# A change to a kernel

A Trainium2 kernel in Tile for eight cores. Each change is traced through the code before it is run; then its result is given, and at the end why.

## The inputs

From the reference program:

~~~python
kernel_name = 'mk_flamingo_gated_d2_seqx_r8_106057'
~~~

The reference program's inputs, by name, type and shape, before any split over the cores:

~~~text
x: bfloat16 [4, 256, 128]
ctx_768: bfloat16 [4, 512, 96]
g_xattn: bfloat16 [2]
g_ffn: bfloat16 [2]
L0_xattn_Wq: bfloat16 [128, 128]
L0_xattn_bq: bfloat16 [128]
L0_xattn_Wk: bfloat16 [96, 128]
L0_xattn_bk: bfloat16 [128]
L0_xattn_Wv: bfloat16 [96, 128]
L0_xattn_bv: bfloat16 [128]
L0_ffn_w_gate: bfloat16 [352, 128]
L0_ffn_w_up: bfloat16 [352, 128]
L0_ffn_w_down: bfloat16 [128, 352]
L1_xattn_Wq: bfloat16 [128, 128]
L1_xattn_bq: bfloat16 [128]
L1_xattn_Wk: bfloat16 [96, 128]
L1_xattn_bk: bfloat16 [128]
L1_xattn_Wv: bfloat16 [96, 128]
L1_xattn_bv: bfloat16 [128]
L1_xattn_W1: bfloat16 [128, 256]
L1_xattn_b1: bfloat16 [256]
L1_xattn_W2: bfloat16 [256, 128]
L1_xattn_b2: bfloat16 [128]
L1_ffn_Wr: bfloat16 [128, 8]
L1_ffn_W1: bfloat16 [8, 128, 512]
L1_ffn_b1: bfloat16 [8, 512]
L1_ffn_W2: bfloat16 [8, 512, 128]
L1_ffn_b2: bfloat16 [8, 128]
~~~

## The kernel

This version passes the check below.

~~~python
import numpy as np
import concourse.tile as tile
from concourse import bass, mybir
F32 = mybir.dt.float32
BF16 = mybir.dt.bfloat16
I32 = mybir.dt.int32
U32 = mybir.dt.uint32
ALU = mybir.AluOpType
AF = mybir.ActivationFunctionType
AX = mybir.AxisListType
ET = mybir.EngineType
EPS = 1e-5
TIE = 1.0 - 2.0 ** -21
RND = 2.0 ** -22
FLOOR = 6e-12
LIMIT = 60.0
SC0 = 1.0 / np.sqrt(128.0)
SC1 = 1.0 / np.sqrt(8.0)
CORES = ("core_a", "core_b", "hbm")
WARM = {'wk0': 3, 'xna': 2, 'pst2': 0, 'pwt': 0, 'pf': 0, 'at1': 2, 'at2': 0, 'at3': 0, 'at4': 0, 'at7': 0, 'dgr': 1, 'hm': 0, 'start': 20, 'pq': 3, 'pst': 3, 'po': 12, 'pkn': 7, 'xq': 21, 'pgu': 4, 'pht0': 40, 'pht1': 4, 'lnc': 7, 'pq1': 8, 'pt0': 4, 'at0': 14, 'at5': 1, 'at6': 0, 'av': 0, 'on': 4, 'ph1': 3, 'py': 6, 'ptr': 6, 'oh': 5, 'xm': 0, 'lnq': 6}
SPLIT = {'pht0': 1, 'start': 1}
def input_shard_spec():
    return {
        "x": (("core_a", "core_b"), "hbm", None),
        "ctx_768": (("core_a", "core_b"), None, None),
        "L0_ffn_w_gate": (CORES, None),
        "L0_ffn_w_up": (CORES, None),
        "L0_ffn_w_down": (CORES, None),
    }
def kernel(tc, ins, outs):
    nc = tc.nc
    with tc.sbuf_pool(name="sb", bufs=1) as sb, tc.manual_schedule():
        body(tc, nc, ins, outs[0], sb)
def body(tc, nc, ins, out, sb):
    v, s, g, pe, sy = nc.vector, nc.scalar, nc.gpsimd, nc.tensor, nc.sync
    group = [list(range(8))]
    def T(name, shape, dt=F32):
        return sb.tile(shape, dt, name=name)
    psum = []
    pool_ids = iter(range(99))
    def psum_pool(bufs):
        cm = tc.psum_pool(name="ps%d" % next(pool_ids), bufs=bufs, reuse_waits="tile")
        psum.append((cm, cm.__enter__()))
    def psum_close():
        psum.pop()[0].__exit__(None, None, None)
    def bank(name, dt=F32):
        return psum[-1][1].tile([128, 512 if dt == F32 else 1024], dt, name=name, tag="bank")
    def pair(name, pool, bufs=2):
        return pool.tile([128, 2, 512], F32, name=name, tag="pair", bufs=bufs)
    spare_pool = tc.psum_pool(name="spare", bufs=1)
    spare = spare_pool.__enter__().tile([128, 512], F32, name="spare")
    psum_pool(7)
    zeros = T("zeros", [128, 512], BF16)
    v.memset(zeros[:], 0.0)
    def warm(key):
        n = WARM.get(key, 1)
        while n > 0:
            k = min(n, SPLIT.get(key, 4))
            pe.matmul(spare[:, 0:128 * k], zeros[:, 0:128], zeros[:, 0:128 * k], start=True, stop=True)
            n -= k
    warm("start")
    xb = T("xb", [128, 128], BF16)
    sy.dma_start(out=xb[:], in_=ins["x"][0])
    wq0 = T("wq0", [128, 128], BF16)
    s.dma_start(out=wq0[:], in_=ins["L0_xattn_Wq"][:, :])
    ctx = T("ctx", [128, 4, 96], BF16)
    sy.dma_start(out=ctx[:], in_=ins["ctx_768"][0].rearrange("(p c) k -> p c k", c=4))
    wk0 = T("wk0", [96, 128], BF16)
    g.dma_start(out=wk0[:], in_=ins["L0_xattn_Wk"][:, :])
    bq0 = T("bq0", [128, 1], BF16)
    sy.dma_start(out=bq0[:], in_=ins["L0_xattn_bq"][:].unsqueeze(1))
    wv0 = T("wv0", [97, 128], BF16)
    sy.dma_start(out=wv0[0:96, :], in_=ins["L0_xattn_Wv"][:, :])
    sy.dma_start(out=wv0[96:97, :], in_=ins["L0_xattn_bv"][:].unsqueeze(0))
    gts = T("gts", [128, 4], BF16)
    sy.dma_start(out=gts[:, 0:2], in_=ins["g_xattn"][:].unsqueeze(0).broadcast_to([128, 2]))
    ws = T("ws", [120, 176], BF16)
    v.memset(ws[0:88, 128:176], 0.0)
    sy.dma_start(out=ws[0:44, 0:128], in_=ins["L0_ffn_w_gate"][:, :])
    sy.dma_start(out=ws[44:88, 0:128], in_=ins["L0_ffn_w_up"][:, :])
    sy.dma_start(out=ws[88:120, :], in_=ins["L0_ffn_w_down"].rearrange("r (h i) -> (r h) i", h=2))
    wk1 = T("wk1", [96, 128], BF16)
    sy.dma_start(out=wk1[:], in_=ins["L1_xattn_Wk"][:, :])
    wv1 = T("wv1", [97, 128], BF16)
    sy.dma_start(out=wv1[0:96, :], in_=ins["L1_xattn_Wv"][:, :])
    sy.dma_start(out=wv1[96:97, :], in_=ins["L1_xattn_bv"][:].unsqueeze(0))
    sy.dma_start(out=gts[:, 2:4], in_=ins["g_ffn"][:].unsqueeze(0).broadcast_to([128, 2]))
    wq1 = T("wq1", [128, 128], BF16)
    sy.dma_start(out=wq1[:], in_=ins["L1_xattn_Wq"][:, :])
    cols = T("cols", [128, 3], BF16)
    sy.dma_start(out=cols[:, 0:1], in_=ins["L1_xattn_bq"][:].unsqueeze(1))
    sy.dma_start(out=cols[:, 1:3], in_=ins["L1_xattn_b1"].rearrange("(j p) -> p j", p=128))
    b2b = T("b2b", [128, 128], BF16)
    sy.dma_start(out=b2b[:], in_=ins["L1_xattn_b2"][:].unsqueeze(0).broadcast_to([128, 128]))
    w11 = T("w11", [128, 256], BF16)
    sy.dma_start(out=w11[:], in_=ins["L1_xattn_W1"][:, :])
    w12 = T("w12", [128, 2, 272], BF16)
    sy.dma_start(out=w12[:, :, 0:128], in_=ins["L1_xattn_W2"].rearrange("(j p) d -> p j d", p=128))
    wr = T("wr", [128, 8], BF16)
    sy.dma_start(out=wr[:], in_=ins["L1_ffn_Wr"][:, :])
    mb1 = T("mb1", [128, 512], BF16)
    mb2 = T("mb2", [128, 128], BF16)
    v.memset(mb1[:], 0.0)
    v.memset(mb2[:], 0.0)
    onesf = T("onesf", [128, 128])
    v.memset(onesf[:], 1.0)
    onesb = T("onesb", [128, 128], BF16)
    v.memset(onesb[:], 1.0)
    euler = T("euler", [128, 8])
    v.memset(euler[:], float(np.exp(np.sqrt(128.0))))
    x3c = T("x3c", [128, 129])
    v.memset(x3c[:, 128:129], float(np.sqrt(128 * EPS)))
    junk = T("junk", [128, 8])
    s.activation(junk[:], onesf[:, 0:8], AF.Exp)
    mean1 = T("mean1", [128, 128], BF16)
    v.memset(mean1[:], 1.0 / 128)
    mhalf = T("mhalf", [128, 1])
    v.memset(mhalf[:], -0.5)
    stats = {}
    for nm in "abc":
        st = stats[nm] = T("st" + nm, [128, 9])
        v.memset(st[:, 6:8], 0.0)
        v.memset(st[:, 8:9], 128 * EPS)
    pay = T("pay", [128, 120])
    wall = T("wall", [128, 8, 120])
    def wall_exchange():
        with tc.collective(replica_groups=group, shared_outs=[wall[:]], sems=1) as cc:
            (recv,) = cc.sems
            yield
            cc.remote_dma_broadcast_einops(wall[:], pay[:], remote_sem=recv, repeat="R p f -> S p R f")
            cc.wait_inc(recv, 16, acquire=[wall[:]])
        yield
    wx = wall_exchange()
    next(wx)
    identb = T("identb", [128, 128], BF16)
    g.affine_select(out=identb[:], in_=onesb[:], pattern=[[-1, 128]], compare_op=ALU.is_equal, fill=0.0, base=0, channel_multiplier=1)
    ident = T("ident", [128, 128])
    g.affine_select(out=ident[:], in_=onesf[:], pattern=[[-1, 128]], compare_op=ALU.is_equal, fill=0.0, base=0, channel_multiplier=1)
    ctxT = T("ctxT", [97, 512], BF16)
    v.memset(ctxT[96:97, :], 1.0)
    v0 = T("v0", [128, 4, 130])
    v.memset(v0[:, :, 128:130], 1.0)
    v.memset(pay[64:128, 88:120], 0.0)
    over = T("over", [128, 2], BF16)
    v.memset(over[:], 0.0)
    v1 = T("v1", [128, 4, 16, 9], BF16)
    v.memset(v1[:, :, :, 8:9], 1.0)
    iota8 = T("iota8", [128, 8], U32)
    for e in range(8):
        v.memset(iota8[:, e:e + 1], e)
    ohT = T("ohT", [128, 128], BF16)
    v.memset(ohT[:], 0.0)
    h2s = []
    for h in range(2):
        t = T("h2%d" % h, [128, 11, 17])
        v.memset(t[:, :, 16:17], FLOOR)
        h2s.append(t)
    def ln_stats(xin, nm, tag="", between=None):
        st = stats[nm]
        v.bn_stats(out=st[:, 0:6], in_=xin)
        if between:
            between()
        mv = T("mv" + nm + tag, [128, 2])
        v.bn_aggr(out=mv[:], in_=st[:])
        rstd = T("rstd" + nm + tag, [128, 1])
        g.tensor_tensor(out=rstd[:], in0=mv[:, 1:2], in1=mhalf[:], op=ALU.pow)
        return mv[:, 0:1], rstd[:]
    def transposed(xin, nm, dt=F32, eng=v):
        p = bank("pt" + nm, dt)
        pe.transpose(p[:, 0:128], xin, ident[:] if dt == F32 else identb[:])
        xt = T("xT" + nm, [128, 128], dt)
        (s.copy if eng is s else v.tensor_copy)(xt[:], p[:, 0:128])
        return xt
    def quant(nm, P, src, red, floor=False, rstd=None, dt=F32, eng=v, out=None):
        nb = src.shape[1]
        n = nb * 16
        w3 = lambda t: t.rearrange("p (b k) -> p b k", k=16)
        bc = lambda t: t.unsqueeze(2).broadcast_to([P, nb, 16])
        am = T("am" + nm, [P, nb])
        v.tensor_reduce(out=am[:], in_=red, axis=AX.X, op=ALU.max, apply_absolute_value=True)
        yield "am"
        rc = T("rc" + nm, [P, nb])
        sneg = T("sneg" + nm, [P, nb], dt)
        if floor:
            v.tensor_scalar(out=am[:], in0=am[:], scalar1=FLOOR, scalar2=None, op0=ALU.max)
        v.reciprocal(rc[:], am[:])
        if rstd is None:
            g.tensor_scalar(out=sneg[:], in0=am[:], scalar1=-1.0 / (6 * RND), scalar2=0.0, op0=ALU.mult, op1=ALU.add)
        yield "rc"
        if rstd is not None:
            v.tensor_scalar(out=rc[:], in0=rc[:], scalar1=FLOOR, scalar2=rstd, op0=ALU.mult, op1=ALU.min)
            yield "rcm"
        xn = T("fx" + nm, [P, n])
        v.scalar_tensor_tensor(out=w3(xn[:]), in0=src, scalar=6 * TIE / (1.0 if rstd is None else FLOOR), in1=bc(rc[:]), op0=ALU.mult, op1=ALU.mult)
        xs = T("fs" + nm, [P, n])
        s.mul(xs[:], xn[:], RND)
        yield "fx"
        ex = T("fe" + nm, [P, n])
        v.tensor_scalar(out=ex[:].bitcast(I32), in0=xn[:].bitcast(I32), scalar1=0x7F800000, scalar2=0x400000, op0=ALU.bitwise_and, op1=ALU.bitwise_or)
        if rstd is not None:
            s6 = T("s6" + nm, [P, nb])
            v.tensor_scalar(out=s6[:], in0=am[:], scalar1=rstd, scalar2=FLOOR, op0=ALU.mult, op1=ALU.max)
            g.tensor_scalar(out=sneg[:], in0=s6[:], scalar1=-1.0 / (6 * RND), scalar2=0.0, op0=ALU.mult, op1=ALU.add)
        yield "fe"
        t = T("ft" + nm, [P, n])
        v.scalar_tensor_tensor(out=t[:], in0=ex[:], scalar=1.5, in1=xs[:], op0=ALU.max, op1=ALU.add)
        yield "ft"
        q = T("fq" + nm, [P, n], dt)
        v.scalar_tensor_tensor(out=q[:], in0=ex[:], scalar=1.5, in1=t[:], op0=ALU.max, op1=ALU.subtract)
        yield "fq"
        r = T("fr" + nm, [P, n], dt)[:] if out is None else out
        for e, b in ((eng, slice(0, nb)),) if not isinstance(eng, tuple) else ((eng[0], slice(0, 6)), (eng[1], slice(6, nb))):
            e.tensor_tensor(out=w3(r)[:, b], in0=w3(q[:])[:, b], in1=bc(sneg[:])[:, b], op=ALU.mult)
        yield r
    def until(gen, stop):
        for x in gen:
            if not isinstance(x, str) or x == stop:
                return x
    mean, rstd = ln_stats(xb[:], "a")
    g.dma_start(out=mb1[0:8, :], in_=ins["L1_ffn_b1"][:, :])
    g.dma_start(out=mb2[0:8, :], in_=ins["L1_ffn_b2"][:, :])
    pw = bank("pw", BF16)
    pe.transpose(pw[:, 0:128], wq0[:], identb[:])
    warm("wk0")
    pe.transpose(pw[:, 128:224], wk0[:], identb[0:96, 0:96])
    wqkT = T("wqkT", [128, 224], BF16)
    s.copy(wqkT[:], pw[:, 0:224])
    pct = bank("pct", BF16)
    for c in range(4):
        pe.transpose(pct[0:96, c * 128:(c + 1) * 128], ctx[:, c, :], identb[:])
    pa = bank("pa")
    a0 = T("a0", [128, 96])
    warm("xna")
    xn = T("xna", [128, 128])
    v.tensor_scalar(out=xn[:], in0=xb[:], scalar1=mean, scalar2=rstd, op0=ALU.subtract, op1=ALU.mult)
    v.tensor_copy(ctxT[0:96, :], pct[0:96, 0:512])
    pta = bank("pta")
    pe.transpose(pta[:, 0:128], xn[:], ident[:])
    pe.matmul(pa[:, 0:96], wqkT[:, 0:128], wqkT[:, 128:224], start=True, stop=True)
    xnT = T("xTa", [128, 128])
    v.tensor_copy(xnT[:], pta[:, 0:128])
    s.copy(a0[:], pa[:, 0:96])
    pb = bank("pb")
    pe.matmul(pb[0:96, 0:1], wqkT[:, 128:224], bq0[:], start=True, stop=True)
    bqk = T("bqk", [96, 1])
    s.copy(bqk[:], pb[0:96, 0:1])
    warm("pq")
    hmask = T("hmask", [128, 4])
    v.tensor_reduce(out=hmask[:], in_=identb[:].rearrange("p (j h d) -> p h j d", h=4, d=8), axis=AX.XY, op=ALU.add)
    bones = T("bones", [128, 16], BF16)
    with nc.allow_low_precision(reason="sums of one 1"):
        v.tensor_reduce(out=bones[:], in_=identb[:].rearrange("p (h d) -> p h d", d=8), axis=AX.X, op=ALU.add)
    pq = bank("pq")
    pe.matmul(pq[0:96, 0:128], a0[:], xnT[:], start=True, stop=True)
    qhi = T("qhi", [96, 128], BF16)
    v.tensor_scalar(out=qhi[:], in0=pq[0:96, 0:128], scalar1=bqk[:], scalar2=None, op0=ALU.add)
    qlo = T("qlo", [96, 128], BF16)
    v.scalar_tensor_tensor(out=qlo[:], in0=pq[0:96, 0:128], scalar=bqk[:], in1=qhi[:], op0=ALU.add, op1=ALU.subtract)
    ws3 = ws[:].rearrange("p (b k) -> p b k", k=16)
    qw = quant("w", 120, ws3, ws3, floor=True, eng=g)
    tg = T("tg", [128, 4])
    p0 = T("p0", [128, 512])
    x1 = T("x1", [128, 128])
    x2 = T("x2", [128, 128])
    x2p = T("x2p", [128, 128], BF16)
    wq1c = T("wq1c", [128, 128], BF16)
    mx = T("mx", [128, 1])
    rs0 = T("rs", [128, 1])
    def scores0(safe):
        pst = bank("pst")
        if safe:
            psc = bank("psc")
            pe.matmul(psc[:], qhi[:], ctxT[0:96, :], start=True, stop=False)
            pe.matmul(psc[:], qlo[:], ctxT[0:96, :], start=False, stop=True)
            v.tensor_reduce(out=mx[:], in_=psc[:], axis=AX.X, op=ALU.max)
            dg = T("dg", [128, 128], BF16)
            v.tensor_scalar(out=dg[:], in0=identb[:], scalar1=mx[:], scalar2=-1.0, op0=ALU.mult, op1=ALU.mult)
        for i, q in enumerate((qhi, qlo)):
            if i and not safe:
                warm("pst2")
            for c in range(4):
                pe.matmul(pst[:, c * 128:(c + 1) * 128], ctxT[0:96, c * 128:(c + 1) * 128], q[:], start=(i == 0 and c == 0), stop=(i == 1 and not safe), skip_group_check=True)
        for c in range(4 * safe):
            pe.matmul(pst[:, c * 128:(c + 1) * 128], onesb[:], dg[:], start=False, stop=True, skip_group_check=True)
        for j in range(2):
            s.activation(p0[:, j * 256:(j + 1) * 256], pst[:, j * 256:(j + 1) * 256], AF.Exp, scale=SC0)
    def attend0(safe):
        if not safe:
            warm("po")
        po = bank("po")
        for c in range(4):
            pe.matmul(po[:, 0:130], p0[:, c * 128:(c + 1) * 128], v0[:, c, :], start=(c == 0), stop=(c == 3))
        if not safe:
            rs = rs0
        else:
            rs = T("rss", [128, 1])
        v.reciprocal(rs[:], po[:, 128:129])
        v.scalar_tensor_tensor(out=x1[:], in0=po[:, 0:128], scalar=rs[:], in1=xb[:], op0=ALU.mult, op1=ALU.add)
        return po
    s.activation(tg[:, 0:2], gts[:, 0:2], AF.Tanh)
    pv = bank("pv")
    for c in range(4):
        pe.matmul(pv[:, c * 128:(c + 1) * 128], ctxT[:, c * 128:(c + 1) * 128], wv0[:], start=True, stop=True)
    warm("pst")
    s.activation(v0[:, :, 0:128], pv[:].rearrange("p (c d) -> p c d", c=4), AF.Copy, scale=tg[:, 0:1])
    scores0(False)
    until(qw, "fq")
    po = attend0(False)
    wq = until(qw, None)
    pwt = bank("pwt")
    pe.transpose(pwt[:, 0:120], wq[:, 0:128], ident[0:120, 0:120])
    pe.transpose(pwt[0:88, 120:240], wq[:, 0:88], ident[0:120, 0:120])
    pe.transpose(pwt[0:88, 240:360], wq[:, 88:176], ident[0:120, 0:120])
    s.copy(pay[:, 0:88], pwt[:, 0:88])
    payb = pay[:].bitcast(BF16)
    sent = s.copy(payb[0:88, 176:240].rearrange("p (j r) -> p j r", j=2), pwt[0:88, 120:360].rearrange("p (j r) -> p j r", j=2)[:, :, 88:120])
    warm("pwt")
    stats1 = ln_stats(x1[:], "b", "", lambda: v.tensor_scalar(out=over[:, 0:1], in0=po[:, 128:129], scalar1=rs0[:], scalar2=float(np.exp(LIMIT)), op0=ALU.max, op1=ALU.is_gt))
    next(wx)
    m1 = T("m1", [128, 8, 512], BF16)
    m2 = T("m2", [128, 8, 4, 128], BF16)
    for d in (sy.dma_start(out=m1[:], in_=ins["L1_ffn_W1"].rearrange("e d f -> d e f")),
              sy.dma_start(out=m2[:], in_=ins["L1_ffn_W2"].rearrange("e (p c) d -> p e c d", c=4))):
        tc.add_manual_dep(d.ins, sent.ins.name, mybir.DependencyInfo(mybir.DependencyClass.Sync, mybir.DependencyReason.DATA), reason="leave the DMA engines to the exchange")
    wallb = wall[:].rearrange("p r f -> p (r f)").bitcast(BF16).rearrange("p (r f) -> p r f", r=8)
    km = T("km", [128, 4, 512], BF16)
    ksq = T("ksq", [128, 512], BF16)
    kn = T("kn", [16, 1])
    k1 = T("k1", [128, 512], BF16)
    def masked_keys(h):
        g.tensor_scalar(out=km[:, h, :], in0=k1[:], scalar1=hmask[:, h:h + 1], scalar2=0.0, op0=ALU.mult, op1=ALU.add)
    def context1():
        pk = bank("pk")
        pe.matmul(pk[:], wk1[:], ctxT[0:96, :], start=True, stop=True)
        pv1 = bank("pv1")
        for c in range(4):
            pe.matmul(pv1[:, c * 128:(c + 1) * 128], ctxT[:, c * 128:(c + 1) * 128], wv1[:], start=True, stop=True)
        s.activation(ksq[:], pk[:], AF.Square)
        s.copy(k1[:], pk[:])
        warm("pkn")
        pkn = bank("pkn")
        pe.matmul(pkn[0:16, :], bones[:], ksq[:], start=True, stop=True)
        pwm = bank("pwm")
        pe.matmul(pwm[:, 0:128], mean1[:], wq1[:], start=True, stop=True)
        warm("xq")
        yield
        s.activation(junk[:], onesf[:, 0:8], AF.Silu)
        s.activation(tg[:, 2:4], gts[:, 2:4], AF.Tanh)
        s.copy(v1[:, :, :, 0:8].rearrange("p c h d -> p (c h) d"), pv1[:].rearrange("p (ch d) -> p ch d", d=8))
        masked_keys(0)
        masked_keys(1)
        v.tensor_tensor(out=wq1c[:], in0=wq1[:], in1=pwm[:, 0:128], op=ALU.subtract)
        yield
        s.copy(cols1[:], cols[:])
        v.tensor_reduce(out=kn[:], in_=pkn[0:16, :], axis=AX.X, op=ALU.max)
        g.tensor_copy(wrf[:], wr[:])
        yield
    c1 = context1()
    cols1 = T("cols1", [128, 3])
    wm = T("wm", [128, 2])
    wrf = T("wrf", [128, 8])
    def ffn0(tag=""):
        mean, rstd = stats1 if not tag else ln_stats(x1[:], "b", tag)
        xc = T("xc" + tag, [128, 128])
        v.tensor_scalar(out=xc[:], in0=x1[:], scalar1=mean, scalar2=None, op0=ALU.subtract)
        xc3 = xc[:].rearrange("p (b k) -> p b k", k=16)
        if not tag:
            next(c1)
        xq = T("xq" + tag, [128, 128])
        hs = [xc3] if tag else [xc3[:, 0:4], xc3[:, 4:8]]
        n = 128 // len(hs)
        for _ in zip(*[quant("x%d" % h + tag, 128, x, x, rstd=rstd, out=xq[:, n * h:n * h + n]) for h, x in enumerate(hs)]):
            pass
        if not tag:
            next(c1)
        xqT = transposed(xq[:], "q" + tag)
        if not tag:
            next(c1)
            warm("pgu")
        pgu, sgs, hTs = [], [], []
        def gate_up(h):
            pgu.append([bank("pg%d" % h), bank("pu%d" % h)])
            R = slice(4 * h, 4 * h + 4)
            gate, up = (q[:, 0:176] for q in pgu[h])
            pe.matmul(gate.rearrange("p (r n) -> p r n", r=4), xqT[:], wall[:, R, 0:44], start=True, stop=True)
            pe.matmul(up.rearrange("p (r n) -> p r n", r=4), xqT[:], wall[:, R, 44:88], start=True, stop=True)
            sg = T("sg%d" % h + tag, [128, 176])
            s.activation(sg[:], gate, AF.Silu)
            sgs.append(sg)
        def product(h):
            v.tensor_tensor(out=h2s[h][:, :, 0:16], in0=sgs[h][:].rearrange("p (b k) -> p b k", k=16), in1=pgu[h][1][:, 0:176].rearrange("p (b k) -> p b k", k=16), op=ALU.mult)
        gate_up(0)
        if tag:
            product(0)
        gate_up(1)
        def flip(h, hq):
            hqT = T("hqT%d" % h + tag, [88, 256], BF16)
            for j in range(2):
                pht = bank("pht%d%d" % (h, j), BF16)
                pe.transpose(pht[0:88, 0:128], hq[:, j * 88:(j + 1) * 88], identb[:])
                (s.copy if j == 1 or h == 0 else v.tensor_copy)(hqT[:, j * 128:(j + 1) * 128], pht[0:88, 0:128])
            hTs.append(hqT)
        qs = [quant("h%d" % h + tag, 128, h2s[h][:, :, 0:16], h2s[h][:], dt=BF16, eng=(g, (v, g))[h]) for h in range(2)]
        if not tag:
            product(0)
        next(qs[0])
        product(1)
        next(qs[0])
        next(qs[1])
        next(qs[0])
        next(qs[1])
        next(qs[0])
        next(qs[1])
        next(qs[0])
        next(qs[1])
        next(qs[0])
        hq0 = next(qs[0])
        next(qs[1])
        next(qs[1])
        if not tag:
            warm("pht0")
        flip(0, hq0)
        if not tag:
            warm("pht1")
        hq1 = next(qs[1])
        if not tag:
            masked_keys(2)
            masked_keys(3)
        flip(1, hq1)
        s.activation(junk[:], onesf[:, 0:8], AF.Exp)
        pf = bank("pf")
        if not tag:
            warm("pf")
        for h in range(2):
            for j in range(2):
                w = wallb[0:88, :, 176 + j * 32:208 + j * 32].rearrange("p r (q h) -> p r q h", h=2)[:, :, :, h]
                pe.matmul(pf[:, 0:128].rearrange("p (r q) -> p r q", r=8), hTs[h][:, j * 128:(j + 1) * 128], w, start=(h == 0 and j == 0), stop=(h == 1 and j == 1))
        v.scalar_tensor_tensor(out=x2p[:], in0=pf[:, 0:128], scalar=tg[:, 2:3], in1=xc[:], op0=ALU.mult, op1=ALU.add)
        return pf
    pf = ffn0()
    p1 = T("p1", [128, 16, 512], BF16)
    on = T("on", [128, 128], BF16)
    q1 = T("q1", [128, 128], BF16)
    def queries1(pf, tag=""):
        st = stats["c"]
        v.bn_stats(out=st[:, 0:6], in_=x2p[:])
        mv = T("mvc" + tag, [128, 2])
        v.bn_aggr(out=mv[:], in_=st[:])
        v.scalar_tensor_tensor(out=x2[:], in0=pf[:, 0:128], scalar=tg[:, 2:3], in1=x1[:], op0=ALU.mult, op1=ALU.add)
        rstd = T("rstdc" + tag, [128, 1])
        g.tensor_tensor(out=rstd[:], in0=mv[:, 1:2], in1=mhalf[:], op=ALU.pow)
        if not tag:
            warm("lnc")
        xT = transposed(x2p[:], "c" + tag, BF16, eng=s)
        if not tag:
            warm("lnq")
        pqr = bank("pqr")
        pe.matmul(pqr[:, 0:128], xT[:], wq1c[:], start=True, stop=True)
        qr = T("qr" + tag, [128, 128], BF16)
        s.copy(qr[:], pqr[:, 0:128])
        dg1 = T("dg1" + tag, [128, 128], BF16)
        v.tensor_scalar(out=dg1[:], in0=identb[:], scalar1=rstd[:], scalar2=None, op0=ALU.mult)
        if not tag:
            warm("pq1")
        pq1 = bank("pq1")
        pe.matmul(pq1[:, 0:128], qr[:], dg1[:], start=True, stop=True)
        v.tensor_scalar(out=q1[:], in0=pq1[:, 0:128], scalar1=cols1[:, 0:1], scalar2=None, op0=ALU.add)
    def at(hh):
        return hh if isinstance(hh, int) else bass.ds(hh, 1)
    def scores1(hh, gp, pt=None):
        pt = pair("pt1", pairs) if pt is None else pt
        for c in range(4):
            for i in range(2):
                gi = 2 * gp + i
                r = slice(gi * 32, gi * 32 + 32)
                o = pt[:, i, c * 128:(c + 1) * 128]
                pe.matmul(o, km[r, hh, c * 128:(c + 1) * 128], q1[r, :], start=True, stop=True)
        return pt
    psum_close()
    psum_pool(1)
    pairs = psum[-1][1]
    po1 = pairs.tile([128, 512], F32, name="po1", tag="acc", bufs=1)
    psum_pool(2)
    queries1(pf)
    warm("pt0")
    v1v = v1[:].rearrange("p c (a r) d -> p c a r d", r=4)
    def av(hh, gp):
        for i in range(2):
            a = 2 * gp + i
            k = a * 3 + hh if hh < 3 else a
            o = (po1 if hh < 3 else po3)[:, k * 9:k * 9 + 9]
            for c in range(4):
                pe.matmul(o, p1[:, hh * 4 + a, c * 128:(c + 1) * 128], v1v[:, c, a, hh, :], start=(c == 0), stop=(c == 3))
    def normalized1(k, r, po, on=on):
        n = 3 if k == 0 else 1
        po4 = po.rearrange("p (a r d) -> p a r d", r=n, d=9)
        rc1 = T("rc1%d" % k, [128, 4, n])
        v.reciprocal(rc1[:], po4[:, :, :, 8])
        v.tensor_tensor(out=on[:].rearrange("p (a r d) -> p a r d", r=4, d=8)[:, :, r, :], in0=po4[:, :, :, 0:8], in1=rc1[:].unsqueeze(3).broadcast_to([128, 4, n, 8]), op=ALU.mult)
    x2b = T("x2b", [128, 128])
    x2c = T("x2c", [128, 128])
    x2r = T("x2r", [128, 8])
    def residual1(tag=""):
        v.scalar_tensor_tensor(out=x2b[:], in0=b2b[:], scalar=tg[:, 1:2], in1=x2[:], op0=ALU.mult, op1=ALU.add)
        stx = T("stx" + tag, [128, 6])
        v.bn_stats(out=stx[:], in_=x2b[:])
        mvx = T("mvx" + tag, [128, 2])
        v.bn_aggr(out=mvx[:], in_=stx[:])
        v.tensor_scalar(out=x2c[:], in0=x2b[:], scalar1=mvx[:, 0:1], scalar2=None, op0=ALU.subtract)
        yield
        x2cT = transposed(x2c[:], "x" + tag)
        yield
        pr = bank("pr")
        pe.matmul(pr[:, 0:8], x2cT[:], wrf[:], start=True, stop=True)
        v.tensor_copy(x2r[:], pr[:, 0:8])
        yield
    onTa = T("onTa", [128, 128], BF16)
    v.memset(onTa[:], 0.0)
    w12T = T("w12T", [128, 256], BF16)
    selB = T("selB", [128, 1])
    mbg = {k: T("mb1%s" % k, [128, 512], BF16) for k in ("B", 7)}
    flag = T("flag", [1, 1], I32)
    def safeguard():
        bad = nc.values_load(flag[0:1, 0:1], min_val=0, max_val=256, skip_runtime_bounds_check_because="the flag is only compared with zero")
        with tc.If(bad > 0):
            scores0(True)
            attend0(True)
            queries1(ffn0("s"), "s")
            for _ in residual1("s"):
                pass
            ons = T("ons", [128, 128], BF16)
            with tc.For_i(0, 4, 1) as hh:
                kmh = T("kmh", [128, 512], BF16)
                v.tensor_copy(kmh[:], km[:, bass.ds(hh, 1), :].rearrange("p o k -> p (o k)"))
                v1h = T("v1h", [128, 4, 4, 9], BF16)
                v.tensor_copy(v1h[:], v1v[:, :, :, bass.ds(hh, 1), :].rearrange("p c a o d -> p c a (o d)"))
                for gi in range(4):
                    r = slice(gi * 32, gi * 32 + 32)
                    psx = bank("psx")
                    pe.matmul(psx[:], q1[r, :], kmh[r, :], start=True, stop=True)
                    mt = T("mt%d" % gi, [128, 1])
                    v.tensor_reduce(out=mt[:], in_=psx[:], axis=AX.X, op=ALU.max)
                    v.tensor_scalar(out=mt[:], in0=mt[:], scalar1=-SC1, scalar2=None, op0=ALU.mult)
                    px = T("px%d" % gi, [128, 512], BF16)
                    s.activation(px[:], psx[:], AF.Exp, bias=mt[:], scale=SC1)
                    pxt = bank("pxt", BF16)
                    for c in range(4):
                        pe.transpose(pxt[:, c * 128:(c + 1) * 128], px[:, c * 128:(c + 1) * 128], identb[:])
                    v.tensor_copy(p1[:, gi, :], pxt[:, 0:512])
                    for c in range(4):
                        pe.matmul(po1[:, 108 + gi * 9:117 + gi * 9], p1[:, gi, c * 128:(c + 1) * 128], v1h[:, c, gi, :], start=(c == 0), stop=(c == 3))
                normalized1(2, bass.ds(hh, 1), po1[:, 108:144], ons)
            pons = bank("pons", BF16)
            pe.transpose(pons[:, 0:128], ons[:], identb[:])
            v.tensor_copy(onTa[:], pons[:, 0:128])
            v.memset(po1[:, 0:108], 0.0)
            v.memset(po1[:, 0:108].rearrange("p (k d) -> p k d", d=9)[:, :, 8:9], 1.0)
            v.memset(p1[:, 8:16, :], 1.0)
            v.memset(v1[:, :, :, 0:8], 0.0)
    r1 = residual1()
    steps = [(hh, gp) for hh in range(4) for gp in range(2)]
    pts = {0: scores1(*steps[0])}
    for k, (hh, gp) in enumerate(steps):
        if k < 6:
            pts[k + 1] = scores1(*steps[k + 1])
        if k == 5:
            psum_close()
            psum_pool(1)
            pts[7] = scores1(*steps[7], pt=pair("pt7", psum[-1][1], 1))
        s.activation(p1[:, hh * 4 + 2 * gp:hh * 4 + 2 * gp + 2, :], pts[k][:], AF.Exp, scale=SC1)
        if 1 <= k < 5:
            av(*steps[k - 1])
        if k == 0:
            qsq = T("qsq", [128, 128], BF16)
            g.tensor_tensor(out=qsq[:], in0=q1[:], in1=q1[:], op=ALU.mult)
            v.tensor_reduce(out=selB[:], in_=ident[:, 0:7], axis=AX.X, op=ALU.add)
            v.tensor_reduce(out=wm[:], in_=w12[:, :, 0:128], axis=AX.X, op=ALU.add)
            next(r1)
            v.tensor_scalar(out=wm[:], in0=wm[:], scalar1=1.0 / 128, scalar2=None, op0=ALU.mult)
            v.tensor_tensor(out=w12[:, :, 128:256], in0=w12[:, :, 0:128], in1=wm[:].unsqueeze(2).broadcast_to([128, 2, 128]), op=ALU.subtract)
        if k == 1:
            pqn = bank("pqn")
            pe.matmul(pqn[0:16, 0:128], bones[:], qsq[:], start=True, stop=True)
            qn = T("qn", [16, 1])
            v.tensor_reduce(out=qn[:], in_=pqn[0:16, 0:128], axis=AX.X, op=ALU.max)
            qk = T("qk", [16, 1])
            v.tensor_tensor(out=qk[:], in0=qn[:], in1=kn[:], op=ALU.mult)
            v.tensor_scalar(out=over[0:16, 1:2], in0=qk[:], scalar1=(LIMIT / SC1) ** 2, scalar2=None, op0=ALU.is_gt)
            for key, sel in (("B", selB[:]), (7, ident[:, 7:8])):
                g.tensor_scalar(out=mbg[key][:], in0=mb1[:], scalar1=sel, scalar2=0.0, op0=ALU.mult, op1=ALU.add)
        if k == 2:
            next(r1)
        if k == 3:
            pwt2 = bank("pwt2", BF16)
            for j in range(2):
                pe.transpose(pwt2[:, j * 128:(j + 1) * 128], w12[:, j, 128:256], identb[:])
            v.tensor_copy(w12T[:], pwt2[:, 0:256])
            next(r1)
        if k == 4:
            pov = bank("pov")
            pe.matmul(pov[0:1, 0:1], over[:, 0:1], onesb[:, 0:1], start=True, stop=False)
            pe.matmul(pov[0:1, 0:1], over[:, 1:2], onesb[:, 0:1], start=False, stop=True)
            v.tensor_copy(flag[:], pov[0:1, 0:1])
            pwr = bank("pwr")
            for j in range(2):
                pe.matmul(pwr[:, j * 8:(j + 1) * 8], w12T[:, j * 128:(j + 1) * 128], wr[:], start=True, stop=True)
            pw3 = pwr[:, 0:16].rearrange("p (j e) -> p j e", e=8)
            v.tensor_copy(w12[:, :, 256:264], pw3)
            v.tensor_tensor(out=w12[:, :, 264:272], in0=pw3, in1=w12[:, :, 256:264], op=ALU.subtract)
        warm("at%d" % k)
    psum_close()
    psum_pool(2)
    safeguard()
    po3 = pair("po3", pairs)[:, 0, :]
    av(2, 0)
    av(2, 1)
    normalized1(0, slice(0, 3), po1[:, 0:108])
    warm("av")
    av(3, 0)
    av(3, 1)
    normalized1(1, slice(3, 4), po3[:, 0:36])
    s.activation(junk[:], onesf[:, 0:8], AF.Gelu)
    ph1 = [bank("ph1a"), bank("ph1b")]
    h1 = T("h1", [128, 256], BF16)
    for j in range(2):
        pe.matmul(ph1[j][:, 0:128], w11[:, j * 128:(j + 1) * 128], onTa[:], start=True, stop=False)
    warm("on")
    pto = pairs.tile([128, 1024], BF16, name="pto", tag="acc", bufs=1)
    pe.transpose(pto[:, 0:128], on[:], identb[:])
    onT = T("onT", [128, 128], BF16)
    v.tensor_copy(onT[:], pto[:, 0:128])
    warm("ph1")
    for j in range(2):
        pe.matmul(ph1[j][:, 0:128], w11[:, j * 128:(j + 1) * 128], onT[:], start=False, stop=True)
    v.tensor_scalar(out=h1[:, 0:128], in0=ph1[0][:, 0:128], scalar1=cols1[:, 1:2], scalar2=0.0, op0=ALU.add, op1=ALU.max)
    s.activation(h1[:, 128:256], ph1[1][:, 0:128], AF.Relu, bias=cols1[:, 2:3])
    warm("py")
    py = bank("py")
    for j in range(2):
        pe.matmul(py[:, 0:264], h1[:, j * 128:(j + 1) * 128], w12[:, j, 0:264], start=(j == 0), stop=False)
        pe.matmul(py[:, 256:264], h1[:, j * 128:(j + 1) * 128], w12[:, j, 264:272], start=False, stop=(j == 1))
    v.scalar_tensor_tensor(out=x3c[:, 0:128], in0=py[:, 128:256], scalar=tg[:, 1:2], in1=x2c[:], op0=ALU.mult, op1=ALU.add)
    warm("ptr")
    ptr = bank("ptr")
    pe.transpose(ptr[:, 0:128], x3c[:, 0:128], ident[:])
    x3Tb = T("x3Tb", [128, 128], BF16)
    s.copy(x3Tb[:], ptr[:, 0:128])
    lg = T("lg", [128, 8])
    v.scalar_tensor_tensor(out=lg[:], in0=py[:, 256:264], scalar=tg[:, 1:2], in1=x2r[:], op0=ALU.mult, op1=ALU.add)
    xsq = T("xsq", [128, 129])
    ssq = T("ssq", [128, 1])
    v.scalar_tensor_tensor(out=xsq[:], in0=x3c[:], scalar=1.0, in1=x3c[:], op0=ALU.mult, op1=ALU.mult, accum_out=ssq[:])
    rstd = T("rstdd", [128, 1])
    g.tensor_tensor(out=rstd[:], in0=ssq[:], in1=mhalf[:], op=ALU.pow)
    l8 = T("l8", [128, 8])
    v.max(out=l8[:], in_=lg[:])
    li = T("li", [128, 8], U32)
    v.max_index(out=li[:], in_max=l8[:], in_values=lg[:])
    oh = T("oh", [128, 8], BF16)
    v.tensor_tensor(out=oh[:], in0=iota8[:], in1=li[:, 0:1].broadcast_to([128, 8]), op=ALU.is_equal)
    x3 = T("x3", [128, 128])
    v.scalar_tensor_tensor(out=x3[:], in0=py[:, 0:128], scalar=tg[:, 1:2], in1=x2b[:], op0=ALU.mult, op1=ALU.add)
    ohr = T("ohr", [128, 8], BF16)
    v.tensor_scalar(out=ohr[:], in0=oh[:], scalar1=rstd[:], scalar2=float(np.sqrt(128.0)), op0=ALU.mult, op1=ALU.mult)
    psum_close()
    psum_close()
    psum_pool(7)
    ph7 = pot = bank("pot")
    pz = bank("pz")
    poh = [bank("poh%d" % k) for k in range(3)]
    poh.append(poh[2])
    warm("oh")
    pe.matmul(pot[0:8, 0:128], oh[:], identb[:], start=True, stop=True)
    s.copy(ohT[0:8, 0:128], pot[0:8, 0:128])
    warm("dgr")
    slot = lambda e: (e % 2 + 2 * (e // 6)) * 128
    for e in range(8):
        pe.matmul(poh[e // 2][:, slot(e):slot(e) + 128], ohr[:, e:e + 1].broadcast_to([128, 128]), identb[:], start=True, stop=True)
    ee = T("ee", [128, 8])
    v.tensor_scalar(out=ee[:], in0=lg[:], scalar1=l8[:, 0:1], scalar2=rstd[:], op0=ALU.subtract, op1=ALU.mult)
    ep = T("ep", [128, 8])
    g.tensor_tensor(out=ep[:], in0=euler[:], in1=ee[:], op=ALU.pow)
    xm = T("xm", [128, 8, 128], BF16)
    m1v = m1[:].rearrange("d e (f c) -> d e c f", c=4)
    for k in range(4):
        pk3 = poh[k][:, slot(2 * k):slot(2 * k) + 256].rearrange("p (e t) -> p e t", e=2)
        v.tensor_tensor(out=xm[:, 2 * k:2 * k + 2, :], in0=pk3, in1=x3Tb[:].unsqueeze(1).broadcast_to([128, 2, 128]), op=ALU.mult)
    ohb = T("ohb", [128, 7, 128], BF16)
    s.activation(ohb[:, 0:2, :].rearrange("p e t -> p (e t)"), poh[0][:, 0:256], AF.Sign)
    s.activation(ohb[:, 2:4, :].rearrange("p e t -> p (e t)"), poh[1][:, 0:256], AF.Sign)
    s.activation(ohb[:, 4:7, :].rearrange("p e t -> p (e t)"), poh[2][:, 0:384], AF.Sign)
    phB = [bank("phB%d" % j) for j in range(2)]
    def first(o, key, e, cs, end):
        for c in cs:
            w = m1v[:, e, c, :] if e is not None else mbg[key][:].rearrange("e (f c) -> e c f", c=4)[:, c, :]
            k = c - cs[0]
            pe.matmul(o[:, k * 128:(k + 1) * 128], w, xm[:, e, :] if e is not None else ohT[:, 0:128], start=(e is None and k == 0), stop=end, skip_group_check=True)
    warm("xm")
    lo, hi, full = (0, 1), (2, 3), (0, 1, 2, 3)
    first(phB[0], "B", None, lo, False)
    first(phB[1], "B", None, hi, False)
    for e in range(4):
        first(phB[0], "B", e, lo, False)
        if e == 1:
            first(phB[1], "B", 0, hi, False)
    for e in (4, 5):
        first(phB[0], "B", e, lo, False)
    first(phB[1], "B", 1, hi, False)
    first(phB[0], "B", 6, lo, True)
    for e in range(2, 7):
        first(phB[1], "B", e, hi, e == 6)
    first(ph7, 7, None, full, False)
    first(ph7, 7, 7, full, True)
    es = T("es", [128, 1])
    v.tensor_reduce(out=es[:], in_=ep[:], axis=AX.X, op=ALU.add)
    pmx = T("pmx", [128, 1])
    v.reciprocal(pmx[:], es[:])
    pgt = T("pgt", [128, 1])
    v.tensor_tensor(out=pgt[:], in0=pmx[:], in1=tg[:, 3:4], op=ALU.mult)
    hg = T("hg", [128, 4, 128], BF16)
    hm = T("hm", [128, 8, 4, 128], BF16)
    for j in range(2):
        s.activation(hg[:, 2 * j:2 * j + 2, :].rearrange("p c t -> p (c t)"), phB[j][:, 0:256], AF.Gelu)
    s.activation(hm[:, 7].rearrange("p c t -> p (c t)"), ph7[:], AF.Gelu)
    pe.matmul(pz[:, 0:128], ohT[:, 0:128], mb2[:], start=True, stop=False)
    def masked(eng, e, n, j):
        cs = slice(2 * j, 2 * j + 2)
        eng.tensor_tensor(out=hm[:, e:e + n, cs, :], in0=hg[:, cs, :].unsqueeze(1).broadcast_to([128, n, 2, 128]), in1=ohb[:, e:e + n, :].unsqueeze(2).broadcast_to([128, n, 2, 128]), op=ALU.mult)
    for j in range(2):
        masked(g, 6, 1, j)
    for j in range(2):
        for e in (0, 2, 4):
            masked(v, e, 2, j)
    warm("hm")
    def second(e, cs=range(4)):
        for c in cs:
            pe.matmul(pz[:, 0:128], hm[:, e, c, :], m2[:, e, c, :], start=False, stop=(e == 5 and c == 3))
    for e in (0, 1, 2, 3, 6, 4, 5):
        second(e, lo)
    second(7)
    for e in (0, 1, 2, 3, 6, 4, 5):
        second(e, hi)
    mine = T("mine", [128, 128], BF16)
    v.scalar_tensor_tensor(out=mine[:], in0=pz[:, 0:128], scalar=pgt[:], in1=x3[:], op0=ALU.mult, op1=ALU.add)
    every = T("every", [128, 1024], BF16)
    with tc.collective(replica_groups=group, shared_outs=[every[:]], sems=1) as cc:
        (recv,) = cc.sems
        cc.remote_dma_broadcast_einops(every[:], mine[:], remote_sem=recv, repeat="R (a b) f -> S (R a) (b f)", sizes={"a": 16})
        cc.wait_inc(recv, 16, acquire=[every[:]])
    sy.dma_start(out=out.rearrange("b s d -> (b s d)").rearrange("(p f) -> p f", p=128), in_=every[:])
    psum_close()
    spare_pool.__exit__(None, None, None)
~~~

## The check

Each version is built for the chip and then run in the instruction-level simulator with its race detector on. The run must end, and the outputs must be finite and agree with the reference within bounds. A version can fail by a data race, a semaphore race, a deadlock, NaN or inf, wrong values, a read of memory that it has not written, or a refusal by the build. The simulator fills memory that was never written with NaN and refuses most reads of bytes that still belong to an earlier tile. Tile gives a tile its slot at its first write; tiles of one tag take their slots in the order in which the code first writes them, while other ready work may be reordered; a deadlock over slots is found when the kernel is built.

## Change 1, to the kernel above

~~~diff
--- before.py
+++ after.py
@@ -19,6 +19,7 @@
 CORES = ("core_a", "core_b", "hbm")
 WARM = {'wk0': 3, 'xna': 2, 'pst2': 0, 'pwt': 0, 'pf': 0, 'at1': 2, 'at2': 0, 'at3': 0, 'at4': 0, 'at7': 0, 'dgr': 1, 'hm': 0, 'start': 20, 'pq': 3, 'pst': 3, 'po': 12, 'pkn': 7, 'xq': 21, 'pgu': 4, 'pht0': 40, 'pht1': 4, 'lnc': 7, 'pq1': 8, 'pt0': 4, 'at0': 14, 'at5': 1, 'at6': 0, 'av': 0, 'on': 4, 'ph1': 3, 'py': 6, 'ptr': 6, 'oh': 5, 'xm': 0, 'lnq': 6}
 SPLIT = {'pht0': 1, 'start': 1}
+FR = mybir.dt.float32r
 def input_shard_spec():
     return {
         "x": (("core_a", "core_b"), "hbm", None),
@@ -382,8 +383,8 @@
             pgu.append([bank("pg%d" % h), bank("pu%d" % h)])
             R = slice(4 * h, 4 * h + 4)
             gate, up = (q[:, 0:176] for q in pgu[h])
-            pe.matmul(gate.rearrange("p (r n) -> p r n", r=4), xqT[:], wall[:, R, 0:44], start=True, stop=True)
-            pe.matmul(up.rearrange("p (r n) -> p r n", r=4), xqT[:], wall[:, R, 44:88], start=True, stop=True)
+            pe.matmul(gate.rearrange("p (r n) -> p r n", r=4), xqT[:].bitcast(FR), wall[:, R, 0:44].bitcast(FR), start=True, stop=True)
+            pe.matmul(up.rearrange("p (r n) -> p r n", r=4), xqT[:].bitcast(FR), wall[:, R, 44:88].bitcast(FR), start=True, stop=True)
             sg = T("sg%d" % h + tag, [128, 176])
             s.activation(sg[:], gate, AF.Silu)
             sgs.append(sg)
~~~

### Trace

1. The hunks in order.
   - Hunk 1 adds the module name `FR = mybir.dt.float32r`. It touches no buffer.
   - Hunk 2 changes the two matmuls inside `gate_up(h)`. The stationary `xqT[:]` and the moving `wall[:, R, 0:44]` and `wall[:, R, 44:88]` are now viewed as `FR`. Outputs, flags, banks, tags and semaphores keep their text.

2. Is `FR` bound before use? It is set at module level beside `SPLIT`, and `gate_up` runs only when `kernel` is traced. The name resolves.

3. Shapes and bytes. float32r has fp32's 4 bytes, so the views keep their element counts.
   - `xqT` is `[128, 128]`, stepped by one element.
   - For h=0, R is 0:4. The gate operand is `[128, 4, 44]` with row step 120 elements, starting at byte 0. The up operand starts at element 44, byte 176.
   - For h=1, R is 4:8. The start is 4·120 = 480 elements, byte 1920, and the up operand starts at element 524, byte 2096.
   - All starts are multiples of 4, and the innermost run of 44 is even. The output is 4·44 = 176 fp32, 704 bytes, inside one 2 KiB bank. These bounds close.

4. Can the bitcast cut a dependency? It is a view of the same tile at the same addresses, so tile access history still sees reads of `xqT` and `wall`. The `wall` bytes are acquired by `cc.wait_inc(recv, 16, acquire=[wall[:]])` in the exchange, run by `next(wx)` ahead of `ffn0()`. The `xqT` bytes come from `v.tensor_copy(xt[:], p[:, 0:128])` in `transposed`. No new reader and no new engine appears, so order and slots are as before.

5. PSUM. `bank("pg%d")` and `bank("pu%d")` are written with `start=True, stop=True`, one matmul each. The Trainium skill on PSUM notes that float32r matmuls force col_grp to 0xf, but the zero region follows the written quadrants. M is 128 here, so all four quadrants are written anyway. Each output has its own bank, so no second group loses its bits.

6. Is each operand legal as float32r? The question is who put the bytes there, and in which dtype.
   - `xt = T("xT" + nm, [128, 128], dt)` has dt=F32, and `v.tensor_copy` writes it as plain fp32.
   - `wall = T("wall", [128, 8, 120])` is F32. It is filled by `cc.remote_dma_broadcast_einops(wall[:], pay[:], ...)`, whose source `pay` is F32 and is written by `s.copy(pay[:, 0:88], pwt[:, 0:88])`.
   - No writer stores float32r. The bitcast sits only on the reading side and converts nothing.

7. Does that difference matter? The Trainium skill on DMA says that a float32r source is read as float32, so a float32r destination always casts. Thus float32r is a storage format that a producer must convert into, not a synonym for fp32. Here neither operand has been converted: `xqT` carries products of fp4 levels and full fp32 scales (`fr = fq * sneg`), and the `wall` weights likewise. A builder that checks the operands of a float32r matmul would find both written as fp32, one of them by a DMA between fp32 tiles. The Trainium skill does not state such a check in so many words, so this is a strong suspicion and not a certainty.

8. If the build let it through, would the values hold? Multiplication would read operands at whatever precision float32r keeps. The result feeds `Silu`, the product in `h2s`, and then fp4 rounding by `quant`. A small relative error flips only levels near a tie, and `TIE` shows that exact ties were being steered. The later top-1 choice by `v.max_index` could also turn on a close pair. The downstream operands `hqT` and `hq` are already BF16, so moderate loss need not break bounds. The finding stays open and ranks below step 7.

9. The safe path. `ffn0("s")` calls the same `gate_up` inside `tc.If(bad > 0)`. Its instructions are built whether or not the branch runs, and `xqT` there comes from the same fp32 `tensor_copy`. Anything refused in step 7 would be met there too.

10. Forecast. Bounds, order, PSUM groups and names close. What remains is the float32r view of bytes that only fp32 writers produced (step 7), met at build before any value exists. Value loss (step 8) can show only after a successful build. The likeliest outcome is a refusal by the build, with a pass as the main alternative.

Verdict before the run: the build refuses it (chance of passing: 29 in 100).

### Result

The version was refused by the build.

~~~text
[INTERNAL_ERROR] [NCC_INLA001] Unhandled exception with message: === BIR verification failed ===
Reason: Instruction output is consumed by FP32r matmult I-433 but is not rounded to FP32r
Instruction: I-197
Opcode: RemoteDMABroadcastHostgenTriggerAnt
Instruction Source: (RemoteDMABroadcastHostgenTriggerAnt: I-197)Source Kernel "test_kernel:timed_kernel"File "kernel.py",line 128
~~~

## Trying a fix

Step 7 found it: the FP32r matmult I-433 in `gate_up` reads `wall`, and I-197, the broadcast emitted at line 128, where the collective opens with `shared_outs=[wall[:]]`, does not round. `xqT` has the same slip. A compute engine must write both operands as float32r; the remote DMA and its bf16 half can stay unchanged.

~~~diff
--- before.py
+++ after.py
@@ -167,8 +167,8 @@
         g.tensor_tensor(out=rstd[:], in0=mv[:, 1:2], in1=mhalf[:], op=ALU.pow)
         return mv[:, 0:1], rstd[:]
-    def transposed(xin, nm, dt=F32, eng=v):
+    def transposed(xin, nm, dt=F32, eng=v, odt=None):
         p = bank("pt" + nm, dt)
         pe.transpose(p[:, 0:128], xin, ident[:] if dt == F32 else identb[:])
-        xt = T("xT" + nm, [128, 128], dt)
+        xt = T("xT" + nm, [128, 128], dt if odt is None else odt)
         (s.copy if eng is s else v.tensor_copy)(xt[:], p[:, 0:128])
         return xt
@@ -325,4 +325,5 @@
         tc.add_manual_dep(d.ins, sent.ins.name, mybir.DependencyInfo(mybir.DependencyClass.Sync, mybir.DependencyReason.DATA), reason="leave the DMA engines to the exchange")
     wallb = wall[:].rearrange("p r f -> p (r f)").bitcast(BF16).rearrange("p (r f) -> p r f", r=8)
+    wallr = T("wallr", [128, 8, 88], FR)
     km = T("km", [128, 4, 512], BF16)
     ksq = T("ksq", [128, 512], BF16)
@@ -375,8 +376,9 @@
         if not tag:
             next(c1)
-        xqT = transposed(xq[:], "q" + tag)
+        xqT = transposed(xq[:], "q" + tag, odt=FR)
         if not tag:
             next(c1)
             warm("pgu")
+            v.tensor_copy(wallr[:], wall[:, :, 0:88])
         pgu, sgs, hTs = [], [], []
         def gate_up(h):
@@ -384,6 +386,6 @@
             R = slice(4 * h, 4 * h + 4)
             gate, up = (q[:, 0:176] for q in pgu[h])
-            pe.matmul(gate.rearrange("p (r n) -> p r n", r=4), xqT[:].bitcast(FR), wall[:, R, 0:44].bitcast(FR), start=True, stop=True)
-            pe.matmul(up.rearrange("p (r n) -> p r n", r=4), xqT[:].bitcast(FR), wall[:, R, 44:88].bitcast(FR), start=True, stop=True)
+            pe.matmul(gate.rearrange("p (r n) -> p r n", r=4), xqT[:], wallr[:, R, 0:44], start=True, stop=True)
+            pe.matmul(up.rearrange("p (r n) -> p r n", r=4), xqT[:], wallr[:, R, 44:88], start=True, stop=True)
             sg = T("sg%d" % h + tag, [128, 176])
             s.activation(sg[:], gate, AF.Silu)
~~~

Both operands now come from Vector copies whose outputs are float32r, so the verifier should find rounded producers. The copy reads `wall` and so waits for the exchange; the safe branch reuses `wallr`. The new tile costs 2816 bytes per partition and no PSUM. The risk is rounding: gate and up values near an fp4 tie may flip, and a close expert choice may change, which the refused build hid. Chance of passing: 66 in 100.

The patched version passed the check.

The run confirms that both operands now have rounded producers and that the outputs stay within bounds; it was not run on a chip. The patch cures the fault for the check and keeps both float32r matmuls. It gives up reading `wall` directly: a Vector copy now stands between exchange and matmuls. "A compute engine must write both operands" is too strong: the message asks for rounding, not for an engine. Whether another writer, such as a DMA that casts to float32r, would satisfy it was not run. No run tested the `xqT` hunk alone.

## Why change 1 failed

The rule comes from the message: an instruction output consumed by an FP32r matmul must be rounded to FP32r. `.bitcast(FR)` relabels the reader's view and rounds nothing. Before the change the same F32 producers fed fp32 matmuls, which ask for no rounding, so the kernel printed at the top passes.

On a chip. The build refuses this version, so no program exists and nothing reaches a chip.

The trace in hindsight. Steps 6 and 7 decided it and hold where they say that no writer stores float32r and that a builder checking the matmul's producers would find one of them a DMA. Step 7 rested partly on a guess, since the rounding check was inferred from the skill's cast rule for DMA; the message settles that doubt. The offsets in step 3 recount correctly. Step 8's question was put to the patched version, whose operands are float32r: its outputs stayed within the bounds of the check. The run does not show how many fp4 levels or expert choices changed, if any.

To carry over. When a matmul reads an operand as float32r, trace every instruction whose output is that operand's tile, remote DMAs and a collective that lists it in `shared_outs` included, and check for each whether its output is rounded to float32r; a view on the reading side does not do it.
